# A change to a kernel

A Trainium2 kernel in raw Bass. Each change is traced through the code before it is run; then its result is given, and at the end why.

## The kernel

This version passes the check below. Parts that the changes do not touch are left out, as marked.

~~~python
import numpy as np
import concourse.bass as bass
from concourse import mybir
from contextlib import ExitStack
ALU = mybir.AluOpType
ACT = mybir.ActivationFunctionType
AX = mybir.AxisListType
F32 = mybir.dt.float32
BF16 = mybir.dt.bfloat16
P = 128
EPS = 1e-5
POOL_B = (2, 5, 8, 10, 12, 14)
# ... lines 13 to 43 left out
def build_mamba(nc, x, norm_w, norm_b, W_in, conv_w, conv_b, W_x, W_dt, b_dt, A_log, D, W_out, x1_d, ident, load_next):
    NS, L, DM = x.shape
# ... lines 46 to 52 left out
    NT = NS * T
    XL = 2
    TT = P // NS
# ... lines 56 to 58 left out
    with ExitStack() as ctx:
        def sb(name, shape, dt=F32):
            return ctx.enter_context(nc.sbuf_tensor(name, shape, dt))
        def ps(name, shape, dt=F32):
            return ctx.enter_context(nc.psum_tensor(name, shape, dt))
        def sem(name):
            return ctx.enter_context(nc.semaphore(name))
# ... lines 66 to 82 left out
        mhalf = sb("mhalf", [P, NT])
        xall = sb("xall", [P, NT, DM])
        stats = sb("stats", [P, T, 6])
# ... lines 86 to 122 left out
        pY = ps("pY", [P, H, L])
        pre = ps("pre", [P, 2, L])
        s_w = sem("weights_loaded")
        s_x = [sem(f"x_loaded{q}") for q in range(XL)]
        s_id = sem("pool_consts")
        s_gate = sem("gate_passed")
        s_z = sem("pads_zeroed")
# ... lines 130 to 132 left out
        s_st = sem("stats_ready")
        s_mv = sem("meanvar_ready")
# ... lines 135 to 163 left out
        s_h = sem("h_ready")
        s_hc = sem("hc_ready")
# ... lines 166 to 168 left out
        s_o = sem("out_psum_ready")
# ... lines 170 to 696 left out
I32 = mybir.dt.int32
U32 = mybir.dt.uint32
BIG = 2.0 ** 100
def wait_if(eng, s, i, per, c):
    if isinstance(i, int) and i * per + c <= 0:
        return
    eng.wait_ge(s, i * per + c)
def attention_weights(nc, ctx, DM, E):
    def sb(name, shape):
        return ctx.enter_context(nc.sbuf_tensor(name, shape, F32))
    return {
        "ident": sb("ident", [P, P]),
# ... lines 709 to 714 left out
        "s_w": ctx.enter_context(nc.semaphore("a_weights")),
    }
def load_attention_weights(nc, sp, aw, Wqkv, bqkv, Wo, bo, g1, be1, Wg):
    DM = Wo.shape[0]
    s_w = aw["s_w"]
# ... lines 720 to 727 left out
def build_attention(nc, shared, aw, x1_d, E, W1, b1, W2, b2, ysort_d, CAP, NT):
    NG = x1_d.shape[0]
    DM = x1_d.shape[2]
    G = 2
    NQ = NG // G
    S = 8
    TT = P // S
    HD = 32
    NH = DM // HD
    SCALE = 1.0 / float(np.sqrt(HD))
    T = G * P
    RK = T + G * E
    C = HD + 1
    NW = N_ATTENTION_WEIGHTS
# ... lines 742 to 750 stand in the diff
            return ctx.enter_context(nc.sbuf_tensor(name, shape, dt))
        def ps(name, shape, dt=F32):
            return ctx.enter_context(nc.psum_tensor(name, shape, dt))
        def sem(name):
            return ctx.enter_context(nc.semaphore(name))
        s_gate = sem("a_gate_passed")
        identb = sb("a_identb", [P, P], BF16)
        mask = sb("a_mask", [P, G, P], BF16)
        mhalf = sb("a_mhalf", [P, G])
# ... lines 760 to 765 left out
        xg = sb("a_xg", [P, 2, G, DM])
        xb = sb("a_xb", [P, 2, G, DM])
# ... lines 768 to 785 left out
        yq = sb("a_yq", [P, G, DM])
        yT = sb("a_yT", [P, T])
# ... lines 788 to 794 left out
        idx = sb("a_idx", [P, 2, G])
# ... lines 796 to 798 left out
        rk = sb("a_rk", [P, G])
# ... lines 800 to 803 left out
        base = sb("a_base", [P, E])
        ended = sb("a_ended", [P, NT, E])
        begun = sb("a_begun", [P, NT, E])
        w = sb("a_w", [P, E])
# ... lines 808 to 816 stand in the diff
        pV = ps("a_pV", [P, 512])
        pO = ps("a_pO", [P, 512])
        pB = ps("a_pB", [P, 512])
# ... lines 820 to 824 left out
        s_xg = [sem("a_x_loaded0"), sem("a_x_loaded1")]
        s_xb = sem("a_x_with_const")
# ... lines 827 to 839 left out
        s_o = sem("a_o_ready")
# ... lines 841 to 845 left out
        s_out = sem("a_out_read")
        s_st = sem("a_stats")
        s_mv = sem("a_meanvar")
        s_ve = sem("a_vareps")
        s_rs = sem("a_rstd")
# ... lines 851 to 857 stand in the diff
        s_lc = sem("a_logits_copied")
        s_rk = sem("a_route_consts")
        s_rd = sem("a_route_dve_consts")
# ... lines 861 to 864 left out
        s_pos = sem("a_place_ready")
        s_ys = sem("a_y_staged")
# ... lines 867 to 869 left out
        s_pad = sem("a_padding_zeroed")
        s_sc4 = [sem("a_scattered0"), sem("a_scattered1")]
# ... lines 872 to 882 left out
        def zero_padding(eng, e):
            r = eng.value_load(pad_i[0:1, e:e + 1], min_val=0, max_val=SPARE - P)
            eng.dma_start(ysort_d[bass.ds(r, P), :], zero[:]).then_inc(s_pad, 16)
        @block.sync
        def _(sp):
            def load(i, k):
# ... lines 889 to 894 stand in the diff
                    sp.dma_start(w1[:, es], W1[es].rearrange("e p f -> p e f")).then_inc(s_ew, 16)
                    sp.dma_start(w2[:, es].rearrange("p e (b d) -> p e b d", d=DM),
                                 W2[es].rearrange("e (b p) d -> p e b d", p=P)).then_inc(s_ew, 16)
            for k in range(2):
                load(k, k)
            expert_weights(0)
# ... lines 901 to 913 stand in the diff
            sp.wait_ge(s_pad, 16 * (E + 1))
        @block.gpsimd
        def _(pool):
            nc.gpsimd.memset(mask[:], -BIG).then_inc(s_mk, 1)
            nc.gpsimd.memset(mhalf[:], -0.5).then_inc(s_mk, 1)
# ... lines 919 to 922 left out
            for d in range(-(S - 1), S):
                nc.gpsimd.affine_select(out=mask[:], in_=mask[:], compare_op=ALU.not_equal, fill=0.0, base=TT * d,
                                        pattern=[[0, G], [-1, P]], channel_multiplier=1).then_inc(s_mk, 1)
# ... lines 926 to 929 left out
            nc.gpsimd.affine_select(out=tri[:], in_=tri[:], compare_op=ALU.is_ge, fill=0.0, base=-1,
                                    pattern=[[1, P]], channel_multiplier=-1).then_inc(s_rk, 1)
            pool.wait_ge(s_cc, 3)
            def step(i, k, q2, first, second, third, fourth):
                if first:
                    pool.wait_ge(s_xg[k], 16 * q2 + 16)
                    wait_if(pool, s_out, i, 1, -1)
                    nc.gpsimd.tensor_tensor(xb[:, k], xg[:, k], cstb[:].unsqueeze(1).to_broadcast([P, G, DM]),
                                            ALU.add).then_inc(s_xb, 1)
                if second:
                    pool.wait_ge(s_ve, i)
                    nc.gpsimd.tensor_tensor(rs[:], ve[:], mhalf[:], ALU.pow).then_inc(s_rs, 1)
                    pool.wait_ge(s_yn, i * G)
                    nc.gpsimd.tensor_tensor(ym[:], yn[:], g1b[:].unsqueeze(1).to_broadcast([P, G, DM]),
# ... lines 944 to 955 stand in the diff
                            out=ysort_d, out_offset=bass.IndirectOffsetOnAxis(ap=pidx[:, 1 - k, g:g + 1], axis=0),
                            in_=yst[:, 1 - k, g], in_offset=None).then_inc(s_sc4[1 - k], 16)
            steps(pool, step)
            for k in range(2):
                pool.wait_ge(s_sc4[k], 16 * G * (NQ // 2))
        NMK = 5 + 2 * S - 1
        @block.scalar
        def _(act):
# ... lines 964 to 977 left out
            def step(i, k, q2, first, second, third, fourth):
                if first:
                    act.wait_ge(s_qk, i + 1)
                    wait_if(act, s_sc, i, 1, 0)
                    nc.scalar.activation(qT[:], pA[:, 0], ACT.Identity, bias=bqs[:, 0:1], scale=SCALE).then_inc(s_qkc, 1)
                    nc.scalar.activation(kT[:], pA[:, 1], ACT.Identity, bias=bq[:, 1:2]).then_inc(s_qkc, 1)
                if second:
                    act.wait_ge(s_pt, i)
                    wait_if(act, s_o, i, 1, -1)
                    nc.scalar.copy(prT[:, 0:2], pS[:, 0:2, 1]).then_inc(s_pta, 1)
                if third:
# ... lines 989 to 995 stand in the diff
                    nc.scalar.copy(oT[:], pB[:, 0:T]).then_inc(s_otc, 1)
                if first and not is_last(i):
                    x_copy(i + 1)
                if first:
                    act.wait_ge(s_sh, i + 1)
                    wait_if(act, s_pt, i, 1, 0)
                    nc.scalar.activation(pr[:], sh[:], ACT.Exp).then_inc(s_ex, 1)
# ... lines 1003 to 1009 stand in the diff
                zero_padding(act, e)
        @block.vector
        def _(dve):
            dve.wait_ge(s_cp, 1)
            nc.vector.tensor_tensor(cst[:], pV[0:1, 256:256 + DM], bor[:], ALU.add).then_inc(s_cc, 1)
            dve.wait_ge(s_mk, NMK)
            nc.vector.memset(run[:], 0.0).then_inc(s_rd, 1)
            nc.vector.tensor_scalar(iot8[:], iot0[:], float(E), None, ALU.add).then_inc(s_rd, 1)
            dve.wait_ge(s_rd, 2)
            def expert_of(i, k):
                n = 4 * (i - 2)
                dve.wait_ge(s_lc, i - 1)
                nc.vector.tensor_reduce(mxl[:], lg[:, k], AX.X, ALU.max).then_inc(s_r3, 1)
                dve.wait_ge(s_r3, n + 1)
                nc.vector.tensor_tensor(eq[:], lg[:, k], mxl[:].unsqueeze(2).to_broadcast([P, G, E]),
                                        ALU.is_equal).then_inc(s_r3, 1)
# ... lines 1026 to 1042 left out
            def place_of(i, k, q2):
# ... lines 1044 to 1047 left out
                nc.vector.tensor_reduce(rk[:], mine[:], AX.X, ALU.add).then_inc(s_r4, 1)
                dve.wait_ge(s_r4, n + 4)
                nc.vector.scalar_tensor_tensor(pos[:], idx[:, 1 - k], float(CAP), rk[:], ALU.mult, ALU.add).then_inc(s_r4, 1)
                dve.wait_ge(s_r4, n + 5)
# ... lines 1052 to 1059 stand in the diff
                if 2 <= i < NQ + 2:
                    expert_of(i, i % 2)
            def step(i, k, q2, first, second, third, fourth):
                if second:
# ... lines 1064 to 1123 left out
            route(NQ + 2)
            step_c = [0]
            def link(ins):
                step_c[0] += 1
# ... lines 1128 to 1134 stand in the diff
                                         thr[:].unsqueeze(1).to_broadcast([P, E, NG]), ALU.is_gt))
            link(nc.vector.tensor_reduce(nt[:], cmp_[:], AX.X, ALU.add))
            link(nc.vector.tensor_tensor_scan(ntc[:], one8[:], nt[:], 0.0, ALU.mult, ALU.add))
            link(nc.vector.tensor_tensor(base[:], ntc[:], nt[:], ALU.subtract))
# ... lines 1139 to 1148 left out
            link(nc.vector.scalar_tensor_tensor(trow[:], tl[:], float(P), trow[:], ALU.mult, ALU.add))
            link(nc.vector.tensor_scalar(trow[:], trow[:], float(SPARE - P * NG), None, ALU.add))
            nc.vector.tensor_copy(trow_i[:], trow[:]).then_inc(s_row, 1)
# ... lines 1152 to 1164 stand in the diff
                pe.wait_ge(s_xg[k], 16 * q2 + 16)
                wait_if(pe, s_qkc, i, 2, 0)
                for g in range(G):
                    mm = nc.tensor.transpose(pA[:, 0, g * P:(g + 1) * P], xg[:, k, g], ident[:])
                mm.then_inc(s_xt, 1)
# ... lines 1170 to 1180 left out
            def step(i, k, q2, first, second, third, fourth):
                if first:
                    pe.wait_ge(s_xtc, i + 1)
                    for j in range(2):
                        mm = nc.tensor.matmul(pA[:, j], wT[:, j], xT[:], start=True, stop=True)
# ... lines 1186 to 1252 left out
                if second:
                    pe.wait_ge(s_on, i)
                    for g in range(G):
                        mm = nc.tensor.transpose(pB[:, g * P:(g + 1) * P], on[:, g], ident[:])
# ... lines 1257 to 1259 left out
                if second:
                    pe.wait_ge(s_otc, i)
                    for g in range(G):
                        c = slice(g * P, (g + 1) * P)
# ... lines 1264 to 1282 stand in the diff
        def ps(name, shape, dt=F32):
# ... lines 1284 to 1594 stand in the diff
            "tl": sb("tile_numbers", [P, NT]),
            "one8": sb("one8", [P, E]),
# ... lines 1597 to 1607 stand in the diff
            @block.gpsimd
            def _(pool):
# ... lines 1610 to 1627 stand in the diff
    x1_d = nc.dram_tensor("x1_grouped", [NS * L // P, P, DM], F32).ap()
    ffn = {n: ins["L0_ffn_" + n] for n in ("Wqkv", "bqkv", "Wo", "bo", "g1", "be1", "g2", "be2", "Wg", "W1", "b1", "W2", "b2")}
    with ExitStack() as ctx:
        aw = attention_weights(nc, ctx, DM, ffn["Wg"].shape[0])
# ... lines 1632 to 1641 left out
def kernel(**inputs):
# ... lines 1643 to 1645 left out
    arrays, ins = {}, {}
# ... lines 1647 to 1649 left out
        ins[name] = nc.dram_tensor(f"in_{name}", a.shape, mybir.dt.from_np(a.dtype), kind="ExternalInput").ap()
# ... lines 1651 to 1654 left out
~~~

## The check

Each version is built for the chip and then run in the instruction-level simulator with its race detector on. The run must end, and the outputs must be finite and agree with the reference within bounds. A version can fail by a data race, a semaphore race, a deadlock, NaN or inf, wrong values, a read of memory that it has not written, or a refusal by the build. The simulator fills memory that was never written with NaN and refuses most reads of bytes that still belong to an earlier tile.

## Change 1, to the kernel above

~~~diff
--- before.py
+++ after.py
@@ -742,9 +742,10 @@
     ES = E // (NQ // 2)
     ident, wnat, wgn, bq, bor, g1b, be1b, s_w = (aw[n] for n in ("ident", "wnat", "wgn", "bq", "bor", "g1b", "be1b", "s_w"))
     w1, w2, b1b, b2b, s_ew = (shared[n] for n in ("w1", "w2", "b1b", "b2b", "s_ew"))
-    yall, run, expert, before, zero = (shared[n] for n in ("yall", "run", "expert", "before", "zero"))
+    run, tok, zero = (shared[n] for n in ("run", "tok", "zero"))
     iot0, erow, thr, tl, one8 = (shared[n] for n in ("iot0", "erow", "thr", "tl", "one8"))
-    pad_i, eid_i, trow_i, pos_u = (shared[n] for n in ("pad_i", "eid_i", "trow_i", "pos_u"))
+    pad_i, eid_i, trow_i = (shared[n] for n in ("pad_i", "eid_i", "trow_i"))
+    ROW = zero.shape[1]
     SPARE = E * CAP
     with ExitStack() as ctx:
         def sb(name, shape, dt=F32):
@@ -808,9 +809,7 @@
         trow = sb("a_trow", [P, NT])
         pad = sb("a_pad", [P, E])
         eid = sb("a_eid", [P, NT])
-        first_of = sb("a_first", [P, NG, E])
-        row = sb("a_row", [P, NG])
-        yst = sb("a_yst", [P, 2, G, DM])
+        yst = sb("a_yst", [P, 2, G, ROW])
         pidx = sb("a_pidx", [P, 2, G], U32)
         pS = ps("a_pS", [P, NH, 2, T])
         pA = ps("a_pA", [P, 2, T])
@@ -851,7 +850,7 @@
         s_yn = sem("a_normalised")
         s_ym = sem("a_scaled")
         s_y = sem("a_y_ready")
-        s_ya = sem("a_y_kept")
+        s_xr = [sem("a_x_staged0"), sem("a_x_staged1")]
         s_yt = sem("a_y_transposed")
         s_ytc = sem("a_yT_copied")
         s_l = sem("a_logits_ready")
@@ -889,6 +888,11 @@
                 wait_if(sp, s_xt, i, 1, -1)
                 wait_if(sp, s_xb, i, 1, -1)
                 sp.dma_start(xg[:, k], x1_d[bass.ds(i * G, G)].rearrange("g p d -> p g d")).then_inc(s_xg[k], 16)
+            def stage_x(i, k, q2):
+                if not (isinstance(q2, int) and q2 == 0):
+                    sp.wait_ge(s_sc4[k], 16 * G * q2)
+                sp.dma_start(yst[:, k, :, DM:2 * DM],
+                             x1_d[bass.ds(i * G, G)].rearrange("g p d -> p g d")).then_inc(s_xr[k], 16)
             def expert_weights(q2):
                 es = bass.ds(q2 * ES, ES)
                 with nc.allow_non_contiguous_dma(reason="rows of weights"):
@@ -901,13 +905,16 @@
             with sp.Fori(1, NQ // 2) as q2:
                 for k in range(2):
                     load(2 * q2 + k, k)
+                    stage_x(2 * q2 + k - 2, k, q2 - 1)
                 expert_weights(q2)
+            for k in range(2):
+                stage_x(NQ - 2 + k, k, NQ // 2 - 1)
             sp.dma_start(b1b[:].rearrange("p e f -> p (e f)"),
                          b1.rearrange("(o e) f -> o (e f)", o=1).broadcast_to([P, b1.shape[0] * b1.shape[1]])).then_inc(s_ew, 16)
             sp.dma_start(b2b[:].rearrange("p e f -> p (e f)"),
                          b2.rearrange("(o e) f -> o (e f)", o=1).broadcast_to([P, b2.shape[0] * b2.shape[1]])).then_inc(s_ew, 16)
             sp.dma_start(ysort_d[SPARE:SPARE + (NT - NG) * P, :].rearrange("(t p) d -> p t d", p=P),
-                         zero[:].unsqueeze(1).to_broadcast([P, NT - NG, DM])).then_inc(s_pad, 16)
+                         zero[:].unsqueeze(1).to_broadcast([P, NT - NG, ROW])).then_inc(s_pad, 16)
             sp.wait_ge(s_row, 1)
             for e in range(E // 2):
                 zero_padding(sp, e)
@@ -944,12 +951,13 @@
                                             ALU.mult).then_inc(s_ym, 1)
                     pool.wait_ge(s_ym, i)
                     wait_if(pool, s_yt, i, 1, -1)
-                    wait_if(pool, s_ys, i, 1, -1)
+                    wait_if(pool, s_ys, i, 2, -2)
                     nc.gpsimd.tensor_tensor(yq[:], ym[:], be1b[:].unsqueeze(1).to_broadcast([P, G, DM]),
                                             ALU.add).then_inc(s_y, 1)
                 if fourth:
-                    pool.wait_ge(s_ys, i - 2)
-                    pool.wait_ge(s_pos, 3 * i - 6)
+                    pool.wait_ge(s_ys, 2 * i - 4)
+                    pool.wait_ge(s_xr[1 - k], 16 * (q2 - 1 + k))
+                    pool.wait_ge(s_pos, i - 2)
                     pool.sem_inc(s_gate, 1)
                     for g in range(G):
                         nc.gpsimd.indirect_dma_start(
@@ -989,7 +997,6 @@
                     act.wait_ge(s_yt, i - 1)
                     wait_if(act, s_l, i, 1, -2)
                     nc.scalar.copy(yT[:], pB[:, 0:T]).then_inc(s_ytc, 1)
-                    nc.scalar.copy(yall[:, bass.ds((i - 2) * G, G)], yq[:]).then_inc(s_ya, 1)
                 if second:
                     act.wait_ge(s_ot, i)
                     wait_if(act, s_po, i, 1, -1)
@@ -1003,7 +1010,9 @@
                 if third:
                     if not (isinstance(i, int) and i < 4):
                         act.wait_ge(s_sc4[k], 16 * G * (q2 - 1))
-                    nc.scalar.copy(yst[:, k], yq[:]).then_inc(s_ys, 1)
+                    nc.scalar.copy(yst[:, k, :, 0:DM], yq[:]).then_inc(s_ys, 1)
+                    nc.scalar.copy(yst[:, k, :, 2 * DM:2 * DM + 1],
+                                   tok[:, bass.ds((i - 2) * G, G)].unsqueeze(2)).then_inc(s_ys, 1)
             steps(act, step)
             act.wait_ge(s_row, 1)
             for e in range(E // 2, E):
@@ -1052,8 +1061,6 @@
                 if not (isinstance(i, int) and i < 5):
                     dve.wait_ge(s_sc4[1 - k], 16 * G * (q2 - 2 + k))
                 nc.vector.tensor_copy(pidx[:, 1 - k], pos[:]).then_inc(s_pos, 1)
-                nc.vector.tensor_copy(before[:, bass.ds((i - 3) * G, G)], rk[:]).then_inc(s_pos, 1)
-                nc.vector.tensor_copy(expert[:, bass.ds((i - 3) * G, G)], idx[:, 1 - k]).then_inc(s_pos, 1)
             def route(i):
                 if 3 <= i < NQ + 3:
                     place_of(i, i % 2, i // 2)
@@ -1128,7 +1135,7 @@
                 ins.then_inc(s_c, 1)
                 dve.wait_ge(s_c, step_c[0])
             dve.wait_ge(s_r4, 5 * NQ)
-            dve.wait_ge(s_pos, 3 * NQ)
+            dve.wait_ge(s_pos, NQ)
             link(nc.vector.tensor_tensor(pad[:], erow[:], run[:], ALU.add))
             nc.vector.tensor_copy(pad_i[:], pad[:]).then_inc(s_row, 1)
             link(nc.vector.tensor_tensor(cmp_[:], run[:].unsqueeze(2).to_broadcast([P, E, NG]),
@@ -1152,13 +1159,6 @@
             link(nc.vector.tensor_reduce(eid[:], ended[:], AX.X, ALU.add))
             link(nc.vector.tensor_scalar(eid[:], eid[:], float(E - 1), None, ALU.min))
             nc.vector.tensor_copy(eid_i[:], eid[:]).then_inc(s_eid, 1)
-            every = [P, NG, E]
-            link(nc.vector.tensor_tensor(first_of[:], iot0[:].unsqueeze(1).to_broadcast(every),
-                                         expert[:].unsqueeze(2).to_broadcast(every), ALU.is_equal))
-            link(nc.vector.tensor_tensor(first_of[:], first_of[:], base[:].unsqueeze(1).to_broadcast(every), ALU.mult))
-            link(nc.vector.tensor_reduce(row[:], first_of[:], AX.X, ALU.add))
-            link(nc.vector.scalar_tensor_tensor(row[:], row[:], float(P), before[:], ALU.mult, ALU.add))
-            link(nc.vector.tensor_copy(pos_u[:], row[:]))
         @block.tensor
         def _(pe):
             def turn_x(i, k, q2):
@@ -1264,19 +1264,18 @@
                         mm = nc.tensor.matmul(pO[:, c], oT[:, c], wT[:, 3], start=True, stop=True)
                     mm.then_inc(s_po, 1)
             steps(pe, step)
-def build_moe(nc, shared, ident, x1_d, g2, be2, W1, b1, W2, b2, ysort_d, osort_d, CAP, NT, out):
-    NG, _, DM = x1_d.shape
-    E, _, DF = W1.shape
+def build_moe(nc, shared, ident, NG, g2, be2, W1, b1, W2, b2, ysort_d, CAP, NT, out):
+    E, DM, DF = W1.shape
     SPARE = E * CAP
     NB = DF // P
-    S = out.shape[0]
-    TT = P // S
-    G = 4
-    NQ = NG // G
-    yall, eid_i, trow_i, pos_u = (shared[n] for n in ("yall", "eid_i", "trow_i", "pos_u"))
+    NTP = NT // 2
+    TOKENS = NG * P
+    XW = DM + 1
+    eid_i, trow_i = (shared[n] for n in ("eid_i", "trow_i"))
     w1, w2, b1b, b2b = shared["w1"], shared["w2"], shared["b1b"], shared["b2b"]
     s_ew = shared["s_ew"]
     NEW = NG // 2 + 2
+    out_rows = out.rearrange("s t d -> (s t) d")
     with ExitStack() as ctx:
         def sb(name, shape, dt=F32):
             return ctx.enter_context(nc.sbuf_tensor(name, shape, dt))
@@ -1284,311 +1283,297 @@
             return ctx.enter_context(nc.psum_tensor(name, shape, dt))
         def sem(name):
             return ctx.enter_context(nc.semaphore(name))
-        mhalf = sb("m_mhalf", [P, G])
-        ys = sb("m_ys", [P, 2, DM])
-        yT = sb("m_yT", [P, 2, P])
+        mhalf = sb("m_mhalf", [P, 2])
+        ys = sb("m_ys", [P, 2, 2, DM])
+        xs = sb("m_xs", [P, 2, 2, XW])
+        yT = sb("m_yT", [P, 2, 2, P])
         hh = sb("m_hh", [P, 2, DF])
         hT = sb("m_hT", [P, 2, NB, P])
-        ob = sb("m_ob", [P, 2, DM])
-        gp = sb("m_gp", [P, 2, G], U32)
-        gb = sb("m_gb", [P, 2, G, DM])
-        xg = sb("m_xg", [P, 2, G, DM])
         g2b = sb("m_g2b", [P, DM])
         be2b = sb("m_be2b", [P, DM])
-        ra, rb = [sb(f"m_r{c}", [P, G, DM]) for c in "ab"]
-        sta, stb = [sb(f"m_st{c}", [P, G, 6]) for c in "ab"]
-        mva, mvb = [sb(f"m_mv{c}", [P, G, 2]) for c in "ab"]
-        vea, veb = [sb(f"m_ve{c}", [P, G]) for c in "ab"]
-        rsa, rsb = [sb(f"m_rs{c}", [P, G]) for c in "ab"]
-        zn = sb("m_zn", [P, G, DM])
-        zm = sb("m_zm", [P, G, DM])
-        z = sb("m_z", [P, G, DM])
-        fo = sb("m_fo", [P, 2, G, DM])
-        pY = ps("m_pY", [P, 2, 512])
+        yb = sb("m_yb", [P, 2, 2, DM])
+        xb = sb("m_xb", [P, 2, 2, DM])
+        ra, rg, rb = [sb(f"m_{c}", [P, 2, DM]) for c in ("ra", "rg", "rb")]
+        sta, stb = [sb(f"m_st{c}", [P, 2, 6]) for c in "ab"]
+        mva, mvb = [sb(f"m_mv{c}", [P, 2, 2]) for c in "ab"]
+        vea, veb = [sb(f"m_ve{c}", [P, 2]) for c in "ab"]
+        rsa, rsb = [sb(f"m_rs{c}", [P, 2]) for c in "ab"]
+        fo = sb("m_fo", [P, 2, 2, DM])
+        orow = sb("m_orow", [P, 2, 2], U32)
+        pT = [ps(f"m_pT{k}", [P, 512]) for k in range(2)]
+        pO = [ps(f"m_pO{k}", [P, 512]) for k in range(2)]
         pH = ps("m_pH", [P, 2, DF])
         pHT = ps("m_pHT", [P, 2, NB * P])
         s_gate = sem("m_gate_passed")
         s_k = sem("m_consts")
         s_w = sem("m_weights")
-        s_ysl = [sem(f"m_tile_loaded{k}") for k in range(2)]
-        s_ty = sem("m_tile_transposed")
-        s_yc = sem("m_tileT_copied")
+        s_ysl = [sem(f"m_y_loaded{k}") for k in range(2)]
+        s_xsl = [sem(f"m_x_loaded{k}") for k in range(2)]
+        s_ty = sem("m_pair_transposed")
+        s_yc = sem("m_pairT_copied")
         s_h = sem("m_hidden_ready")
         s_hb = sem("m_hidden_biased")
         s_ht = sem("m_hidden_transposed")
         s_hc = sem("m_hiddenT_copied")
-        s_o = sem("m_out_ready")
-        s_ob = sem("m_out_biased")
-        s_osd = [sem(f"m_out_stored{k}") for k in range(2)]
-        s_gst = sem("m_gather_staged")
-        s_g = [sem(f"m_gathered{k}") for k in range(2)]
-        s_xg = [sem(f"m_x_loaded{k}") for k in range(2)]
-        s_ra, s_rb = [sem(f"m_res_ready_{c}") for c in "ab"]
+        s_o = sem("m_pair_out_ready")
+        s_yb = sem("m_y_biased")
+        s_xb = sem("m_x_biased")
+        s_ra = sem("m_sum_ready")
         s_sta, s_stb = [sem(f"m_stats_{c}") for c in "ab"]
         s_mva, s_mvb = [sem(f"m_meanvar_{c}") for c in "ab"]
         s_vea, s_veb = [sem(f"m_vareps_{c}") for c in "ab"]
         s_rsa, s_rsb = [sem(f"m_rstd_{c}") for c in "ab"]
-        s_zn = sem("m_normalised")
-        s_zm = sem("m_scaled")
-        s_z = sem("m_z_ready")
+        s_rg = sem("m_scaled")
+        s_rb = sem("m_second_sum_ready")
+        s_ix = sem("m_rows_ready")
         s_fo = sem("m_final_ready")
         s_out = [sem(f"m_stored{k}") for k in range(2)]
         block = ctx.enter_context(nc.Block())
-        NTP = NT // 2
+        def before(q, par):
+            return (q, 0) if par else (q - 1, 1)
+        def after(q, par):
+            return (q + 1, 0) if par else (q, 1)
+        def has(q, par):
+            return not isinstance(q, int) or 0 <= 2 * q + par < NTP
+        def pairs(eng, step):
+            for n in range(3):
+                step(n // 2, n % 2)
+            with eng.Fori(1, NTP // 2 - 2) as m:
+                step(m, 1)
+                step(m + 1, 0)
+            for n in range(NTP - 3, NTP + 2):
+                step(n // 2, n % 2)
+        def rows_from(eng, q, par, k):
+            return eng.value_load(trow_i[0:1, bass.ds((2 * q + par) * 2 + k, 1)], min_val=0,
+                                  max_val=SPARE + (NT - NG - 1) * P)
+        def expert(eng, q, par, k):
+            return eng.value_load(eid_i[0:1, bass.ds((2 * q + par) * 2 + k, 1)], min_val=0, max_val=E - 1)
         @block.sync
         def _(sp):
             sp.dma_start(g2b[:], g2.rearrange("(o d) -> o d", o=1).broadcast_to([P, DM])).then_inc(s_w, 16)
             sp.dma_start(be2b[:], be2.rearrange("(o d) -> o d", o=1).broadcast_to([P, DM])).then_inc(s_w, 16)
-            def tile(j, k):
-                wait_if(sp, s_ty, j, 1, -1)
-                r = sp.value_load(trow_i[0:1, bass.ds(j, 1)], min_val=0, max_val=SPARE + (NT - NG - 1) * P)
-                sp.dma_start(ys[:, k], ysort_d[bass.ds(r, P), :]).then_inc(s_ysl[k], 16)
-            for k in range(2):
-                tile(k, k)
-            with sp.Fori(1, NTP) as n:
+            def load_y(q, par):
+                n = 2 * q + par
+                wait_if(sp, s_ty, n, 1, -1)
+                wait_if(sp, s_yb, n, 2, -2)
                 for k in range(2):
-                    tile(2 * n + k, k)
-            def xload(q, k):
-                wait_if(sp, s_rb, q, 1, -1)
-                sp.dma_start(xg[:, k], x1_d[bass.ds(q * G, G)].rearrange("g p d -> p g d")).then_inc(s_xg[k], 16)
-            def put(q, k):
-                sp.wait_ge(s_fo, q + 1)
-                for s in range(S):
-                    sp.dma_start(out[s, bass.ds(q * G * TT, G * TT), :].rearrange("(g t) d -> t g d", g=G),
-                                 fo[s * TT:(s + 1) * TT, k]).then_inc(s_out[k], 16)
-            for k in range(2):
-                xload(k, k)
-            with sp.Fori(1, NQ // 2) as q2:
+                    sp.dma_start(ys[:, par, k], ysort_d[bass.ds(rows_from(sp, q, par, k), P), 0:DM]).then_inc(s_ysl[par], 16)
+            def load_x(q, par):
+                n = 2 * q + par
+                wait_if(sp, s_xb, n, 1, -1)
+                wait_if(sp, s_ix, n, 1, -1)
                 for k in range(2):
-                    xload(2 * q2 + k, k)
-                    put(2 * q2 + k - 2, k)
-            for k in range(2):
-                put(NQ - 2 + k, k)
-            for k in range(2):
-                sp.wait_ge(s_out[k], 16 * S * (NQ // 2))
-        def final_steps(eng, step):
-            for k in range(2):
-                step(k, k, 0, True, k >= 1, True)
-            with eng.Fori(1, NQ // 2 - 1) as q2:
-                for k in range(2):
-                    step(2 * q2 + k, k, q2, True, True, True)
-            for k in range(2):
-                step(NQ - 2 + k, k, NQ // 2 - 1, True, True, False)
-            step(NQ, 0, NQ // 2, False, True, False)
+                    sp.dma_start(xs[:, par, k],
+                                 ysort_d[bass.ds(rows_from(sp, q, par, k), P), DM:DM + XW]).then_inc(s_xsl[par], 16)
+            def step(q, par):
+                if has(q, par):
+                    load_x(q, par)
+                if has(q + 1, par):
+                    load_y(q + 1, par)
+            for par in range(2):
+                load_y(0, par)
+            pairs(sp, step)
         @block.gpsimd
         def _(pool):
             nc.gpsimd.memset(mhalf[:], -0.5).then_inc(s_k, 1)
+            pool.wait_ge(s_k, 1)
+            pool.wait_ge(s_w, 32)
+            def add_biases(q, par):
+                n = 2 * q + par
+                pool.wait_ge(s_ysl[par], 32 * q + 32)
+                wait_if(pool, s_ra, n, 1, -1)
+                for k in range(2):
+                    e = expert(pool, q, par, k)
+                    nc.gpsimd.tensor_tensor(yb[:, par, k], ys[:, par, k],
+                                            b2b[:, bass.ds(e, 1)].rearrange("p o f -> p (o f)"), ALU.add).then_inc(s_yb, 1)
+                pool.wait_ge(s_xsl[par], 32 * q + 32)
+                wait_if(pool, s_rb, n, 1, -1)
+                nc.gpsimd.tensor_tensor(xb[:, par], xs[:, par, :, 0:DM],
+                                        be2b[:].unsqueeze(1).to_broadcast([P, 2, DM]), ALU.add).then_inc(s_xb, 1)
+            def scatter(q, par):
+                pool.wait_ge(s_ix, 2 * q + par + 1)
+                pool.wait_ge(s_fo, 2 * (2 * q + par) + 2)
+                pool.sem_inc(s_gate, 1)
+                for k in range(2):
+                    nc.gpsimd.indirect_dma_start(
+                        out=out_rows, out_offset=bass.IndirectOffsetOnAxis(ap=orow[:, par, k:k + 1], axis=0),
+                        in_=fo[:, par, k], in_offset=None, bounds_check=TOKENS - 1,
+                        oob_is_err=False).then_inc(s_out[par], 16)
+            def step(q, par):
+                n = 2 * q + par
+                if has(q, par):
+                    add_biases(q, par)
+                if has(*before(q, par)):
+                    pool.wait_ge(s_vea, n)
+                    wait_if(pool, s_rb, n, 1, -1)
+                    nc.gpsimd.tensor_tensor(rsa[:], vea[:], mhalf[:], ALU.pow).then_inc(s_rsa, 1)
+                if has(q - 1, par):
+                    scatter(q - 1, par)
+                if has(*before(q, par)):
+                    pool.wait_ge(s_veb, n)
+                    nc.gpsimd.tensor_tensor(rsb[:], veb[:], mhalf[:], ALU.pow).then_inc(s_rsb, 1)
+            pairs(pool, step)
             for k in range(2):
-                pool.wait_ge(s_osd[k], 16 * NTP)
-            def gather(k, ts):
-                for t in ts:
-                    nc.gpsimd.indirect_dma_start(
-                        out=gb[:, k, t], out_offset=None, in_=osort_d,
-                        in_offset=bass.IndirectOffsetOnAxis(ap=gp[:, k, t:t + 1], axis=0)).then_inc(s_g[k], 16)
-            def step(i, k, q2, first, second, more):
-                if first:
-                    pool.wait_ge(s_vea, i + 1)
-                    wait_if(pool, s_zn, i, G, 0)
-                    nc.gpsimd.tensor_tensor(rsa[:], vea[:], mhalf[:], ALU.pow).then_inc(s_rsa, 1)
-                if second:
-                    pool.wait_ge(s_veb, i)
-                    wait_if(pool, s_fo, i, 1, -1)
-                    nc.gpsimd.tensor_tensor(rsb[:], veb[:], mhalf[:], ALU.pow).then_inc(s_rsb, 1)
-                if more:
-                    pool.wait_ge(s_gst, i + 3)
-                    pool.sem_inc(s_gate, 1)
-                    gather(k, range(G // 2))
-                if first:
-                    pool.wait_ge(s_zm, i + 1)
-                    wait_if(pool, s_rb, i, 1, 0)
-                    nc.gpsimd.tensor_tensor(z[:], zm[:], be2b[:].unsqueeze(1).to_broadcast([P, G, DM]),
-                                            ALU.add).then_inc(s_z, 1)
-                if more:
-                    gather(k, range(G // 2, G))
-            pool.wait_ge(s_w, 32)
-            pool.wait_ge(s_k, 1)
-            pool.wait_ge(s_gst, 2)
-            for k in range(2):
-                gather(k, range(G))
-            final_steps(pool, step)
+                pool.wait_ge(s_out[k], 32 * (NTP // 2))
         @block.vector
         def _(dve):
             dve.wait_ge(s_ew, 16 * NEW)
-            def hidden(j, k, e):
-                dve.wait_ge(s_h, j + 1)
-                wait_if(dve, s_ht, j, 1, -1)
-                nc.vector.tensor_tensor(hh[:, k], pH[:, k], b1b[:, bass.ds(e, 1)].rearrange("p o f -> p (o f)"),
-                                        ALU.add).then_inc(s_hb, 1)
-            def outb(j, k, e, j2):
-                dve.wait_ge(s_o, j + 1)
-                wait_if(dve, s_osd[k], j2, 16, 0)
-                nc.vector.tensor_tensor(ob[:, k], pY[:, k, P:2 * P], b2b[:, bass.ds(e, 1)].rearrange("p o f -> p (o f)"),
-                                        ALU.add).then_inc(s_ob, 1)
-            def expert(j):
-                return dve.value_load(eid_i[0:1, bass.ds(j, 1)], min_val=0, max_val=E - 1)
-            def pair(n, last=False):
-                if not last:
-                    for k in range(2):
-                        hidden(2 * n + 2 + k, k, expert(2 * n + 2 + k))
+            dve.wait_ge(s_w, 32)
+            def hidden(q, par):
                 for k in range(2):
-                    outb(2 * n + k, k, expert(2 * n + k), n)
-            for k in range(2):
-                hidden(k, k, expert(k))
-            pair(0)
-            with dve.Fori(1, NTP - 1) as n:
-                pair(n)
-            pair(NTP - 1, last=True)
-            def stage_index(q, k):
-                nc.vector.tensor_copy(gp[:, k], pos_u[:, bass.ds(q * G, G)]).then_inc(s_gst, 1)
+                    j = 2 * (2 * q + par) + k
+                    e = expert(dve, q, par, k)
+                    dve.wait_ge(s_h, j + 1)
+                    wait_if(dve, s_ht, j, 1, -1)
+                    nc.vector.tensor_tensor(hh[:, k], pH[:, k], b1b[:, bass.ds(e, 1)].rearrange("p o f -> p (o f)"),
+                                            ALU.add).then_inc(s_hb, 1)
             def stats(n, src, st, s_st, mv, s_mv, ve, s_ve):
-                for t in range(G):
+                for t in range(2):
                     nc.vector.bn_stats(st[:, t], src[:, t]).then_inc(s_st, 1)
-                dve.wait_ge(s_st, G * n)
+                dve.wait_ge(s_st, 2 * n + 2)
                 dve.sem_inc(s_gate, 1)
-                for t in range(G):
+                for t in range(2):
                     nc.vector.bn_aggr(mv[:, t], st[:, t]).then_inc(s_mv, 1)
-                dve.wait_ge(s_mv, G * n)
+                dve.wait_ge(s_mv, 2 * n + 2)
                 nc.vector.tensor_scalar(ve[:], mv[:, :, 1], EPS, None, ALU.add).then_inc(s_ve, 1)
-            def step(i, k, q2, first, second, more):
-                if first:
-                    dve.wait_ge(s_g[k], 16 * G * q2 + 16 * G)
-                    wait_if(dve, s_zn, i, G, 0)
-                    nc.vector.tensor_tensor(ra[:], gb[:, k], yall[:, bass.ds(i * G, G)], ALU.add).then_inc(s_ra, 1)
-                    dve.wait_ge(s_ra, i + 1)
-                    if more:
-                        stage_index(i + 2, k)
-                    wait_if(dve, s_rsa, i, 1, 0)
-                    stats(i + 1, ra, sta, s_sta, mva, s_mva, vea, s_vea)
-                if second:
-                    dve.wait_ge(s_z, i)
-                    if k == 0:
-                        dve.wait_ge(s_xg[1], 16 * q2)
-                    else:
-                        dve.wait_ge(s_xg[0], 16 * q2 + 16)
-                    wait_if(dve, s_fo, i, 1, -1)
-                    nc.vector.tensor_tensor(rb[:], z[:], xg[:, 1 - k], ALU.add).then_inc(s_rb, 1)
-                    dve.wait_ge(s_rb, i)
-                    wait_if(dve, s_rsb, i, 1, -1)
-                    stats(i, rb, stb, s_stb, mvb, s_mvb, veb, s_veb)
-                if first:
-                    dve.wait_ge(s_rsa, i + 1)
-                    wait_if(dve, s_zm, i, 1, 0)
-                    for t in range(G):
-                        nc.vector.tensor_scalar(zn[:, t], ra[:, t], mva[:, t, 0:1], rsa[:, t:t + 1], ALU.subtract,
-                                                ALU.mult).then_inc(s_zn, 1)
-                    dve.wait_ge(s_zn, G * (i + 1))
-                    wait_if(dve, s_z, i, 1, 0)
-                    nc.vector.tensor_tensor(zm[:], zn[:], g2b[:].unsqueeze(1).to_broadcast([P, G, DM]),
-                                            ALU.mult).then_inc(s_zm, 1)
-                if second:
-                    dve.wait_ge(s_rsb, i)
-                    if k == 0 and not (isinstance(q2, int) and q2 <= 1):
-                        dve.wait_ge(s_out[1], 16 * S * (q2 - 1))
-                    if k == 1 and not (isinstance(q2, int) and q2 == 0):
-                        dve.wait_ge(s_out[0], 16 * S * q2)
-                    for t in range(G):
-                        ins = nc.vector.tensor_scalar(fo[:, 1 - k, t], rb[:, t], mvb[:, t, 0:1], rsb[:, t:t + 1],
-                                                      ALU.subtract, ALU.mult)
-                    ins.then_inc(s_fo, 1)
-            dve.wait_ge(s_w, 32)
-            for k in range(2):
-                stage_index(k, k)
-            final_steps(dve, step)
+            def first_norm(q, par):
+                n = 2 * q + par
+                dve.wait_ge(s_o, n + 1)
+                dve.wait_ge(s_yb, 2 * n + 2)
+                nc.vector.tensor_tensor(ra[:], pO[par][:, 0:2 * DM].rearrange("p (k d) -> p k d", k=2), yb[:, par],
+                                        ALU.add).then_inc(s_ra, 1)
+                dve.wait_ge(s_xsl[par], 32 * q + 32)
+                if not (isinstance(q, int) and q == 0):
+                    dve.wait_ge(s_out[par], 32 * q)
+                nc.vector.tensor_copy(orow[:, par], xs[:, par, :, DM]).then_inc(s_ix, 1)
+                dve.wait_ge(s_ra, n + 1)
+                wait_if(dve, s_rsa, n, 1, 0)
+                stats(n, ra, sta, s_sta, mva, s_mva, vea, s_vea)
+            def second_norm(q, par):
+                n = 2 * q + par
+                for t in range(2):
+                    nc.vector.scalar_tensor_tensor(rg[:, t], ra[:, t], mva[:, t, 0:1], g2b[:], ALU.subtract,
+                                                   ALU.mult).then_inc(s_rg, 1)
+                dve.wait_ge(s_rsa, n + 1)
+                dve.wait_ge(s_rg, 2 * n + 2)
+                dve.wait_ge(s_xb, n + 1)
+                dve.sem_inc(s_gate, 1)
+                for t in range(2):
+                    ins = nc.vector.scalar_tensor_tensor(rb[:, t], rg[:, t], rsa[:, t:t + 1], xb[:, par, t], ALU.mult,
+                                                         ALU.add)
+                ins.then_inc(s_rb, 1)
+                dve.wait_ge(s_rb, n + 1)
+                wait_if(dve, s_rsb, n, 1, 0)
+                stats(n, rb, stb, s_stb, mvb, s_mvb, veb, s_veb)
+            def final(q, par):
+                n = 2 * q + par
+                dve.wait_ge(s_rsb, n + 1)
+                if not (isinstance(q, int) and q == 0):
+                    dve.wait_ge(s_out[par], 32 * q)
+                for t in range(2):
+                    nc.vector.tensor_scalar(fo[:, par, t], rb[:, t], mvb[:, t, 0:1], rsb[:, t:t + 1], ALU.subtract,
+                                            ALU.mult).then_inc(s_fo, 1)
+            def step(q, par):
+                if has(*before(q, par)):
+                    first_norm(*before(q, par))
+                if has(*after(q, par)):
+                    hidden(*after(q, par))
+                if has(q - 1, par):
+                    final(q - 1, par)
+                if has(*before(q, par)):
+                    second_norm(*before(q, par))
+            hidden(0, 0)
+            pairs(dve, step)
         @block.scalar
         def _(act):
-            def tile(j, k):
-                act.wait_ge(s_ty, j + 1)
-                wait_if(act, s_h, j, 1, -1)
-                nc.scalar.copy(yT[:, k], pY[:, k, 0:P]).then_inc(s_yc, 1)
-            def relu(j, k):
-                act.wait_ge(s_ht, j + 1)
-                wait_if(act, s_o, j, 1, -1)
-                nc.scalar.activation(hT[:, k], pHT[:, k].rearrange("p (b t) -> p b t", b=NB), ACT.Relu).then_inc(s_hc, 1)
-            def store(j, k):
-                act.wait_ge(s_ob, j + 1)
-                act.dma_start(osort_d[bass.ds(j * P, P), :], ob[:, k]).then_inc(s_osd[k], 16)
-            def pair(n, first=False, last=False):
+            def pair_copy(q, par):
+                n = 2 * q + par
+                act.wait_ge(s_ty, n + 1)
+                wait_if(act, s_h, n, 2, -2)
+                nc.scalar.copy(yT[:, par].rearrange("p k t -> p (k t)"), pT[par][:, 0:2 * P]).then_inc(s_yc, 1)
+            def relu(q, par):
                 for k in range(2):
-                    if not last:
-                        tile(2 * n + 2 + k, k)
-                for k in range(2):
-                    if not first:
-                        store(2 * n - 2 + k, k)
-                for k in range(2):
-                    relu(2 * n + k, k)
-            for k in range(2):
-                tile(k, k)
-            pair(0, first=True)
-            with act.Fori(1, NTP - 1) as n:
-                pair(n)
-            pair(NTP - 1, last=True)
-            for k in range(2):
-                store(NT - 2 + k, k)
+                    j = 2 * (2 * q + par) + k
+                    act.wait_ge(s_ht, j + 1)
+                    wait_if(act, s_o, 2 * q + par, 1, 0)
+                    nc.scalar.activation(hT[:, k], pHT[:, k].rearrange("p (b t) -> p b t", b=NB),
+                                         ACT.Relu).then_inc(s_hc, 1)
+            def step(q, par):
+                if has(*after(q, par)):
+                    pair_copy(*after(q, par))
+                if has(q, par):
+                    relu(q, par)
+            pair_copy(0, 0)
+            pairs(act, step)
         @block.tensor
         def _(pe):
             pe.wait_ge(s_ew, 16 * NEW)
-            def turn(j, k, j2):
-                pe.wait_ge(s_ysl[k], 16 * j2 + 16)
-                wait_if(pe, s_ob, j, 1, -3)
-                nc.tensor.transpose(pY[:, k, 0:P], ys[:, k], ident[:]).then_inc(s_ty, 1)
-            def up(j, k, e):
-                pe.wait_ge(s_yc, j + 1)
-                wait_if(pe, s_hb, j, 1, -1)
-                nc.tensor.matmul(pH[:, k], yT[:, k], w1[:, bass.ds(e, 1)].rearrange("p o f -> p (o f)"), start=True,
-                                 stop=True).then_inc(s_h, 1)
-            def turn_hidden(j, k):
-                pe.wait_ge(s_hb, j + 1)
-                wait_if(pe, s_hc, j, 1, -1)
-                for b in range(NB):
-                    mm = nc.tensor.transpose(pHT[:, k, b * P:(b + 1) * P], hh[:, k, b * P:(b + 1) * P], ident[:])
-                mm.then_inc(s_ht, 1)
-            def down(j, k, e):
-                pe.wait_ge(s_hc, j + 1)
-                for b in range(NB):
-                    mm = nc.tensor.matmul(pY[:, k, P:2 * P], hT[:, k, b],
-                                          w2[:, bass.ds(e, 1), b * DM:(b + 1) * DM].rearrange("p o d -> p (o d)"),
-                                          start=(b == 0), stop=(b == NB - 1))
+            def turn(q, par):
+                n = 2 * q + par
+                pe.wait_ge(s_ysl[par], 32 * q + 32)
+                wait_if(pe, s_yc, n, 1, -1)
+                for k in range(2):
+                    mm = nc.tensor.transpose(pT[par][:, k * P:(k + 1) * P], ys[:, par, k], ident[:])
+                mm.then_inc(s_ty, 1)
+            def up(q, par):
+                pe.wait_ge(s_yc, 2 * q + par + 1)
+                for k in range(2):
+                    j = 2 * (2 * q + par) + k
+                    e = expert(pe, q, par, k)
+                    wait_if(pe, s_hb, j, 1, -1)
+                    nc.tensor.matmul(pH[:, k], yT[:, par, k], w1[:, bass.ds(e, 1)].rearrange("p o f -> p (o f)"), start=True,
+                                     stop=True).then_inc(s_h, 1)
+            def turn_hidden(q, par):
+                for k in range(2):
+                    j = 2 * (2 * q + par) + k
+                    pe.wait_ge(s_hb, j + 1)
+                    wait_if(pe, s_hc, j, 1, -1)
+                    for b in range(NB):
+                        mm = nc.tensor.transpose(pHT[:, k, b * P:(b + 1) * P], hh[:, k, b * P:(b + 1) * P], ident[:])
+                    mm.then_inc(s_ht, 1)
+            def down(q, par):
+                n = 2 * q + par
+                wait_if(pe, s_ra, n, 1, -1)
+                for k in range(2):
+                    e = expert(pe, q, par, k)
+                    pe.wait_ge(s_hc, 2 * n + k + 1)
+                    for b in range(NB):
+                        mm = nc.tensor.matmul(pO[par][:, k * DM:(k + 1) * DM], hT[:, k, b],
+                                              w2[:, bass.ds(e, 1), b * DM:(b + 1) * DM].rearrange("p o d -> p (o d)"),
+                                              start=(b == 0), stop=(b == NB - 1))
                 mm.then_inc(s_o, 1)
-            def expert(j):
-                return pe.value_load(eid_i[0:1, bass.ds(j, 1)], min_val=0, max_val=E - 1)
-            def pair(n, last=False):
-                if not last:
-                    for k in range(2):
-                        turn(2 * n + 2 + k, k, n + 1)
-                for k in range(2):
-                    turn_hidden(2 * n + k, k)
-                if not last:
-                    for k in range(2):
-                        up(2 * n + 2 + k, k, expert(2 * n + 2 + k))
-                for k in range(2):
-                    down(2 * n + k, k, expert(2 * n + k))
-            for k in range(2):
-                turn(k, k, 0)
-            for k in range(2):
-                up(k, k, expert(k))
-            pair(0)
-            with pe.Fori(1, NTP - 1) as n:
-                pair(n)
-            pair(NTP - 1, last=True)
+            def step(q, par):
+                if has(*after(q, par)):
+                    turn(*after(q, par))
+                if has(q, par):
+                    turn_hidden(q, par)
+                if has(*after(q, par)):
+                    up(*after(q, par))
+                if has(q, par):
+                    down(q, par)
+            turn(0, 0)
+            up(0, 0)
+            pairs(pe, step)
 def build_ffn(nc, aw, x1_d, g2, be2, W1, b1, W2, b2, out):
     NG, _, DM = x1_d.shape
     E, _, DF = W1.shape
     NT = -(-(NG + E - 1) // 2) * 2
     CAP = NG * P + P
-    ysort_d = nc.dram_tensor("ysort", [E * CAP + (NT - NG) * P, DM], F32).ap()
-    osort_d = nc.dram_tensor("osort", [NT * P, DM], F32).ap()
+    S = out.shape[0]
+    TT = P // S
+    L = out.shape[1]
+    ROW = 2 * DM + 4
+    ysort_d = nc.dram_tensor("ysort", [E * CAP + (NT - NG) * P, ROW], F32).ap()
     with ExitStack() as ctx:
         def sb(name, shape, dt=F32):
             return ctx.enter_context(nc.sbuf_tensor(name, shape, dt))
         shared = {
-            "yall": sb("yall", [P, NG, DM]),
             "w1": sb("w1", [P, E, DF]), "w2": sb("w2", [P, E, DF]),
             "b1b": sb("b1b", [P, E, DF]), "b2b": sb("b2b", [P, E, DM]),
             "s_ew": ctx.enter_context(nc.semaphore("expert_weights")),
             "run": sb("tokens_so_far", [P, E]),
-            "expert": sb("expert", [P, NG]),
-            "before": sb("before", [P, NG]),
-            "zero": sb("zero", [P, DM]),
+            "tok": sb("token_rows", [P, NG]),
+            "zero": sb("zero", [P, ROW]),
             "iot0": sb("iota0", [P, E]),
             "erow": sb("expert_row", [P, E]),
             "thr": sb("thresholds", [P, NG]),
@@ -1597,11 +1582,12 @@
             "pad_i": sb("padding_rows", [P, E], I32),
             "eid_i": sb("tile_experts", [P, NT], I32),
             "trow_i": sb("tile_rows", [P, NT], I32),
-            "pos_u": sb("output_rows", [P, NG], U32),
         }
         e_i = sb("iota_e", [P, E], I32)
         thr_i = sb("iota_thr", [P, NG], I32)
         tl_i = sb("iota_tile", [P, NT], I32)
+        tk_i = sb("iota_token", [P, NG], I32)
+        sq_i = sb("iota_part", [P, NG], I32)
         s_iota = ctx.enter_context(nc.semaphore("iotas_ready"))
         s_const = ctx.enter_context(nc.semaphore("routing_consts"))
         with nc.Block() as block:
@@ -1610,18 +1596,26 @@
                 nc.gpsimd.iota(e_i[:], pattern=[[1, E]], base=0, channel_multiplier=0).then_inc(s_iota, 1)
                 nc.gpsimd.iota(thr_i[:], pattern=[[P, NG]], base=0, channel_multiplier=0).then_inc(s_iota, 1)
                 nc.gpsimd.iota(tl_i[:], pattern=[[1, NT]], base=0, channel_multiplier=0).then_inc(s_iota, 1)
+                nc.gpsimd.iota(tk_i[:], pattern=[[TT, NG]], base=0, channel_multiplier=1).then_inc(s_iota, 1)
+                nc.gpsimd.iota(sq_i[:], pattern=[[0, NG]], base=0, channel_multiplier=1).then_inc(s_iota, 1)
             @block.vector
             def _(dve):
                 nc.vector.memset(shared["zero"][:], 0.0).then_inc(s_const, 1)
                 nc.vector.memset(shared["one8"][:], 1.0).then_inc(s_const, 1)
-                dve.wait_ge(s_iota, 3)
+                dve.wait_ge(s_iota, 5)
                 nc.vector.tensor_copy(shared["iot0"][:], e_i[:]).then_inc(s_const, 1)
                 nc.vector.tensor_scalar(shared["erow"][:], e_i[:], float(CAP), None, ALU.mult).then_inc(s_const, 1)
                 nc.vector.tensor_copy(shared["thr"][:], thr_i[:]).then_inc(s_const, 1)
                 nc.vector.tensor_copy(shared["tl"][:], tl_i[:]).then_inc(s_const, 1)
-                dve.wait_ge(s_const, 6)
+                nc.vector.tensor_scalar(sq_i[:], sq_i[:], TT.bit_length() - 1, None,
+                                        ALU.logical_shift_right).then_inc(s_const, 1)
+                dve.wait_ge(s_const, 7)
+                nc.vector.memset(shared["zero"][:, 2 * DM:2 * DM + 1], float(2 * NG * P)).then_inc(s_const, 1)
+                nc.vector.scalar_tensor_tensor(shared["tok"][:], sq_i[:], float(L - TT), tk_i[:], ALU.mult,
+                                               ALU.add).then_inc(s_const, 1)
+                dve.wait_ge(s_const, 9)
         build_attention(nc, shared, aw, x1_d, E, W1, b1, W2, b2, ysort_d, CAP, NT)
-        build_moe(nc, shared, aw["ident"], x1_d, g2, be2, W1, b1, W2, b2, ysort_d, osort_d, CAP, NT, out)
+        build_moe(nc, shared, aw["ident"], NG, g2, be2, W1, b1, W2, b2, ysort_d, CAP, NT, out)
 def build(nc, ins, out):
     x = ins["L0_attn_x"]
     NS, L, DM = x.shape
~~~

### Trace

1. The hunks, in the diff's order.
- Attention setup: drops `yall`, `expert`, `before`, `pos_u`; adds `tok` and `ROW`.
- `yst` becomes `[P, 2, G, ROW]`; `first_of` and `row` go. `s_ya` is replaced by `s_xr[2]`.
- SP: `stage_x` loads x into `yst[..., DM:2*DM]`; the zero DMA is ROW wide.
- Pool: waits on `s_ys`, `s_xr`, `s_pos` are recounted.
- ACT: the `yall` copy goes; `yst[..., 0:DM]` and column `2*DM` are written.
- DVE: `s_pos` is 1 per pair instead of 3; the `pos_u` computation goes.
- `build_moe` is rewritten: tile pairs, PSUM `pT[2]`, `pO[2]`, `pH`, `pHT`; `b2b` moves from DVE to Pool; both norms follow at once and the output is scattered by row number.
- `build_ffn`: `ysort_d` is ROW wide; new iotas, `tok`, and a row marker in `zero`.

2. Sizes. A transpose of `xg[:, k, g]` fills 128 output partitions, so DM = 128, ROW = 260 and XW = 129. E = 8 is taken from `one8`. The value of NG is not printed; NG = 16 (NQ = 8, NT = 24, NTP = 12) serves for hand runs.

3. Constants. `s_const`: two memsets, four copies or scales and the shift make 7, then two more make 9. The second `zero` memset follows the wait for 7. `tok` = (p>>4)*(L-16) + p + 16g. With p = 16s+t this is sL + 16g + t, the row in `out_rows`. All values are far below 2^24. Both iotas are covered by `s_iota` 5.

4. Attention counts. Pool at step i scatters pair i-3 from slot 1-k. At i=3 (k=1, q2=1): `s_xr[0]` ≥ 16, `s_ys` ≥ 2, `s_pos` ≥ 1. At i=4 (k=0, q2=2): `s_xr[1]` ≥ 16, `s_ys` ≥ 4. At i=10: slot 1, 16*4, pair 7 being the fourth there. All fit. `wait_if(pool, s_ys, i, 2, -2)` asks for 2(i-1), both ACT copies of every earlier pair whose `yq` must be free.

5. Can `stage_x` stall the x loads? At q2=2 SP loads pair 4, then stages pair 2 after `s_sc4[0]` ≥ 32, the scatter of pair 0 at step 3. Step 3 needs no x later than pair 4. It then loads pair 5 and stages pair 3 after pair 1's scatter at step 4, whose x (pairs 4, 5) is loaded. No cycle. Reuse of each slot is closed by those `s_sc4` waits.

6. Columns of `yst`: 0:128 from ACT, 128:256 from the x DMA, 256 from `tok`. Who writes 257 to 259? No printed line. `in_=yst[:, 1 - k, g]` moves all 260, so three never-written columns go to `ysort_d`. They are not read again: the loads take `0:DM` and `DM:DM+XW`, ending at 257. No arithmetic meets them. A checker that objects to a mere DMA copy of such bytes would stop here; this stays a possible G or E.

7. `pairs` with NTP=12: n = 0,1,2; the loop m=1..3 gives 3 to 8; then 9 to 13. Each pair is visited once per role. Guards at n=12, 13 leave `first_norm(11)`, `second_norm(11)`, `final(10)`, `final(11)`, Pool's `rsa` and `rsb` for pair 11, and the last scatters.

8. Does step n close a cycle? SP: `load_x(n)` needs `s_xb` and `s_ix` of n-2; `load_y(n+2)` needs `s_yb` ≥ 2n+2, and those adds precede Pool's x wait. Pool: `add_biases(n)` needs `s_ra`, `s_rb` of n-2. DVE `first_norm(n-1)` needs `s_out` from the scatter of n-3, in Pool step n-1. Pool's `rsa` for n-1 follows `s_vea` n; the scatter of n-2 follows `final(n-2)`, which DVE runs before `second_norm(n-1)`. PE `down(n)` needs `relu(n)`, which needs `s_ht` from `turn_hidden(n)` earlier in that step. Everything points backwards; first and last trips agree.

9. Single buffers. `rb` is read by `final(n-2)` and overwritten in `second_norm(n-1)`, with no DVE wait on `s_fo`. Between them lies `dve.wait_ge(s_rg, 2 * n + 2)`, on later instructions of DVE; the Trainium skill's PSUM page says the VectorE queue is strict FIFO, and its VectorE page says that a held-off next op starts only once the pipe empties. A wait on a later completion therefore covers the older read. `rg` is covered by `s_rb`, `ra` by `s_rg`, `rsa` by Pool's `s_rb` wait, and `rsb` by `s_veb`, which follows the older `final`.

10. PSUM. `pT[par]` is rewritten after `s_yc` ≥ n-1, the copy of n-2. `pO[par]` is rewritten after `s_ra` ≥ n-1. Two groups in one `pO` bank run in sequence on disjoint columns. Only one PSUM operand enters `first_norm`. `pH` and `pHT` keep their per-slot waits.

11. Output. Padding rows carry 4096 against `bounds_check=TOKENS - 1` = 2047, so they are dropped. `orow` is guarded by `s_out[par]` and `s_ix`. `s_ysl`, `s_xsl` and `s_out` hold one pair in flight each and are awaited at full counts.

12. Now the moved reads. `b2b` was read by DVE, behind `dve.wait_ge(s_ew, 16 * NEW)`. It is now read by Pool: `nc.gpsimd.tensor_tensor(yb[:, par, k], ys[:, par, k], b2b[...])`. Which line orders Pool after the load? Its writer is the SP DMA `sp.dma_start(b2b[:]...).then_inc(s_ew, 16)` near the attention block's end. Pool waits on `s_k` 1, `s_w` 32 and `s_ysl[0]` 32, then reads; `wait_if(pool, s_ra, 0, 1, -1)` emits nothing at n = 0 or 1.

13. Could an edge reach Pool indirectly? `s_w` and `s_ysl` come from SP DMAs, and SP never waits for `s_ew`; its `load_y` waits emit nothing at n=0 and 1. SP ends attention with `s_pad` alone. Pool's own tail waits for `s_sc4`. Only DVE and PE wait for `s_ew` here, and neither precedes Pool's first add. A meeting of engines between blocks, if there is one, would not await an outstanding SP DMA by itself; the printed code waits for `s_ew` explicitly after that boundary.

14. Does the later zero DMA's `s_pad` stand in? The skill's DMA page says completion is not FIFO per issuing engine and names the DMA's own completion semaphore as the order an author has. A strongly ordered increment covers earlier writes of the same SDMA engine, but that is a property of the engines, not a wait on the `b2b` load. The read at n=0 is therefore unordered with the `b2b` write.

15. Ranking: the unordered `b2b` read exists on every schedule and is what a race detector reports. The three unwritten columns occur earlier but feed nothing. Counts, deadlock and values held in the traced trips. The forecast is a data race on `b2b`, with doubt over whether the builder's block end or queue order supplies the edge.

Verdict before the run: it fails with a data race (chance of passing: 32 in 100).

### Result

The version read memory that it had not written, or went out of bounds.

~~~text
RuntimeError: Attempt to read data for sbuf tensor a_yst (id: 145) accessed memory that's potentially conflicting with
  - dtu (line 61, 
~~~

## Trying a fix

Step 6 names this fault: `a_yst` columns 257 to 259 are never written, so the scatter reads bytes still owned by `dtu`; the message is cut after line 61. Dropping those columns from `ROW` suffices. Step 12's separate unordered `b2b` read gets Pool's missing `s_ew` wait.

~~~diff
--- before.py
+++ after.py
@@ -1379,4 +1379,5 @@
             pool.wait_ge(s_k, 1)
             pool.wait_ge(s_w, 32)
+            pool.wait_ge(s_ew, 16 * NEW)
             def add_biases(q, par):
                 n = 2 * q + par
@@ -1563,5 +1564,5 @@
     TT = P // S
     L = out.shape[1]
-    ROW = 2 * DM + 4
+    ROW = 2 * DM + 1
     ysort_d = nc.dram_tensor("ysort", [E * CAP + (NT - NG) * P, ROW], F32).ap()
     with ExitStack() as ctx:
~~~

With `ROW` 257, the y, x and token columns cover the whole scattered row, and `DM + XW` ends exactly there; `zero` shrinks with it. Rows of 1028 bytes stay aligned to fp32. The count `16 * NEW` is the one DVE and PE already await, so it adds no deadlock. The remaining risk is a later fault in the rewritten `build_moe`, which never ran, especially the reuse of `rb` without a wait on `s_fo`. Chance of passing: 77 in 100.

The patched version passed the check.

The run confirms that 257 columns with three writers satisfy the check; the patched version was not run on a chip. `ROW` cures the fault and gives up three spare columns. The Pool wait was not tested alone and adds order that a chip does not need: "Step 12's separate unordered `b2b` read" is false there, since `s_pad` and then `s_ysl` already order that read after the load. No other printed place needs the same repair.

## Why change 1 failed

The deciding rule is the check's own: a DMA source counts as a read, whether or not its bytes are used later. Before the change `yst` was DM wide, and ACT's copy of `yq` filled every column that the scatter moved.

On a chip only stray bytes would move: `ysort_d` is read back as `0:DM` and `DM:DM + XW`, ending at column 257. Only the checker objects.

The trace in hindsight. Step 6 found the three columns, then set them aside because "No arithmetic meets them". The stated check refuses the read itself, and step 15 ranked it below a supposed later race although the scatter comes first.

Steps 14 and 15 called the `b2b` read unordered, and the try followed them. SP passes `sp.wait_ge(s_pad, 16 * (E + 1))` before `load_y`, whose `s_ysl` Pool awaits. The `b2b` load and the later zero DMA both have 128 as slowest dim, so the Trainium skill's DMA page gives k = 16 on the same engines, and each strongly ordered increment lands only after that engine's earlier writes. Step 14 quoted that property and refused its consequence. The patched version carries Pool's own wait for `s_ew`, so its pass does not test that order, nor show whether the race detector counts it.

To carry over. When a staging row is widened and a DMA moves the whole row, add up the columns its writers cover against the source's width; under this check an unwritten pad fails even if no later load takes it.
